# A change to a kernel

A Trainium2 kernel in raw Bass. Each change is traced through the code before it is run; then its result is given, and at the end why.

## The inputs

From the reference program:

~~~python
kernel_name = 'mk_gnn_preln_d4_gnn_r64_c1bc0d'
~~~

The reference program's inputs, by name, type and shape:

~~~text
x: float32 [100000, 128]
src: int32 [25000]
dst: int32 [25000]
edge_attr_128: float32 [25000, 128]
edge_type_9: int32 [25000]
L0_gnn_W_neigh1: float32 [128, 128]
L0_gnn_W_self1: float32 [128, 128]
L0_gnn_b_self1: float32 [128]
L0_gnn_W_neigh2: float32 [128, 128]
L0_gnn_W_self2: float32 [128, 128]
L0_gnn_b_self2: float32 [128]
L0_gnn_W_neigh3: float32 [128, 128]
L0_gnn_W_self3: float32 [128, 128]
L0_gnn_b_self3: float32 [128]
L1_gnn_W_O: float32 [128, 128]
L1_gnn_b_O: float32 [128]
L1_gnn_W_I: float32 [128, 128]
L1_gnn_b_I: float32 [128]
L1_gnn_W_S: float32 [128, 128]
L1_gnn_b_S: float32 [128]
L1_gnn_gamma: float32 [128]
L1_gnn_beta: float32 [128]
L2_gnn_W_msg: float32 [128, 128]
L2_gnn_b_msg: float32 [128]
L2_gnn_edge_embed: float32 [9, 128]
L2_gnn_W_ih: float32 [384, 128]
L2_gnn_W_hh: float32 [384, 128]
L2_gnn_b_ih: float32 [384]
L2_gnn_b_hh: float32 [384]
L3_gnn_W: float32 [128, 128]
L3_gnn_b: float32 [128]
~~~

## The kernel

This version passes the check below. Parts that the changes do not touch are left out, as marked.

~~~python
from contextlib import ExitStack
import concourse.bass as bass
from concourse import mybir
F32 = mybir.dt.float32
BF16 = mybir.dt.bfloat16
I32 = mybir.dt.int32
ALU = mybir.AluOpType
ACT = mybir.ActivationFunctionType
AX = mybir.AxisListType
D = 128
TILE = 4
ROWS = TILE * 128
EP = 125
EG = TILE * EP
# ... lines 15 to 17 left out
def sweep(eng, first, n, last, body, unroll=4, back=3, ahead=3, special=1):
# ... lines 19 to 23 left out
        for first, n, last, _, body in parts:
# ... lines 25 to 35 left out
def slot_value(g, s, slots=4):
# ... lines 37 to 39 left out
        self.nc, self.ctx, self.N, self.E = nc, ctx, N, E
    def sb(self, name, shape, dt=F32):
        return self.ctx.enter_context(self.nc.sbuf_tensor(name, shape, dt))
    def sem(self, name):
        return self.ctx.enter_context(self.nc.semaphore(name))
# ... lines 45 to 49 left out
def load_weights(nc, m, a):
# ... lines 51 to 77 left out
    raw = early.enter_context(nc.sbuf_tensor("weights_raw", [128, len(mats), D], F32))
# ... lines 79 to 102 left out
        def _(pool):
            nc.gpsimd.memset(m.ident[:], 0.0).then_inc(s_ms, 1)
            nc.gpsimd.memset(m.ones[:], 1.0).then_inc(s_ms, 1)
            nc.gpsimd.memset(m.col["eps"], LN_EPS).then_inc(s_ms, 1)
            nc.gpsimd.memset(m.minus_half[:], -0.5).then_inc(s_ms, 1)
            nc.gpsimd.iota(ids[:], [[0, 1]], base=0, channel_multiplier=1, allow_small_or_imprecise_dtypes=True).then_inc(s_ms, 1)
            pool.wait_ge(s_ms, 5)
            nc.gpsimd.affine_select(out=m.ident[:], in_=m.ident[:], compare_op=ALU.not_equal, fill=1.0, base=0,
                                    pattern=[[-1, 128]], channel_multiplier=1).then_inc(s_id, 1)
        @block.tensor
        def _(pe):
            pe.wait_ge(s_id, 1)
            pe.wait_ge(s_in, 16 * (len(mats) + len(cols) + 4))
            for k in range(len(mats)):
                if k >= 8:
                    pe.wait_ge(s_c, k - 7)
                nc.tensor.transpose(m.bank[k % 8][:, 0:128], raw[:, k, :], m.ident[:]).then_inc(s_t, 1)
# ... lines 120 to 132 left out
                    nc.vector.tensor_tensor(rest[k + 1][:], rest[k][:], piece[k][:], ALU.subtract).then_inc(s_b, 1)
# ... lines 134 to 140 stand in the diff
        return [self.sb(f"{name}_{k}", shape, dt) for k in range(count)]
    def sem(self, name):
        self.used.append(self.m.nc.alloc_semaphore(f"{self.name}_{name}"))
        return self.used[-1]
# ... lines 145 to 152 left out
class Flow:
# ... lines 154 to 162 left out
            self.wait(sem, g + 1)
# ... lines 164 to 171 stand in the diff
            eng.wait_ge(sems[v], per * len(range(v, n, 4)))
class DenseFirst:
    def __init__(self, nc, m, a, P, first_group, n):
        N = m.N
        x_dram = a["x"]
        sb, groups = P.sb, -(-N // ROWS)
        last_chunk = first_group + n == groups
        x = [sb(f"x{k}", [128, TILE, D]) for k in range(4)]
        xb = [sb(f"xb{k}", [128, TILE, D]) for k in range(4)]
# ... lines 181 to 193 left out
        s_x = P.sems("d1_x_in")
# ... lines 195 to 346 left out
                        last = nc.tensor.matmul(pG[:, j * D:(j + 1) * D], hT[q][:, j * 128:(j + 1) * 128], m.w["S"],
                                                start=True, stop=True)
# ... lines 349 to 363 left out
def beside(nc, m, a, P, chunk, sync=None, vector=None, gpsimd=None, tensor=None, sync_once=None, sync_end=None, vector_end=None,
           gpsimd_end=None):
# ... lines 366 to 372 left out
        def _(sp):
            if sync_once:
                sync_once(sp)
            sweeps(sp, dense.sync, sync)
            dense.stored(sp)
            if sync_end:
                sync_end(sp)
        @block.vector
        def _(dve):
            sweeps(dve, dense.vector, vector)
            if vector_end:
                vector_end(dve)
        @block.scalar
        def _(act):
            sweeps(act, dense.scalar, None)
        @block.gpsimd
        def _(pool):
            sweeps(pool, dense.gpsimd, gpsimd)
            if gpsimd_end:
                gpsimd_end(pool)
        @block.tensor
        def _(pe):
            sweeps(pe, dense.tensor, tensor)
def order_edges(nc, m, a):
    E = m.E
    T = E // EP
    n = T // TILE
    SPAN = E // EP
    PIECE = E // 5
# ... lines 402 to 409 stand in the diff
        b, blate = P.sb("borders", [EP - 1, 2], I32), P.sb("border_descents", [EP - 1, 1])
        total, flag = P.sb("descents_of_row", [EP, 1]), P.sb("unsorted", [1, 1], I32)
        s_d, s_v, s_t, s_c = P.sem("keys"), P.sem("dve"), P.sem("pe"), P.sem("copied")
        with nc.Block() as block:
            @block.sync
            def _(sp):
                sp.dma_start(d[:], a["dst"].rearrange("(p t) -> p t", p=EP)).then_inc(s_d, 16)
                sp.dma_start(b[:], a["dst"][SPAN - 1:SPAN - 1 + (EP - 1) * SPAN].rearrange("(p t) -> p t", t=SPAN)[:, 0:2]).then_inc(s_d, 16)
                for k in ("dst", "src", "edge_type_9"):
                    sp.dma_start(m.edge[k].rearrange("(p t) -> p t", p=EP), a[k].rearrange("(p t) -> p t", p=EP)).then_inc(s_c, 16)
# ... lines 420 to 425 stand in the diff
                dve.wait_ge(s_d, 32)
# ... lines 427 to 434 left out
            def _(pe):
                pe.wait_ge(s_v, 3)
                nc.tensor.matmul(m.bank[0][0:1, 0:1], total[:], m.ones[0:EP, 0:1], start=True, stop=False)
                nc.tensor.matmul(m.bank[0][0:1, 0:1], blate[:], m.ones[0:EP - 1, 0:1], start=False, stop=True).then_inc(s_t, 1)
        unsorted = nc.values_load(flag[0:1, 0:1], min_val=0, max_val=1)
        keys, less = P.sb("all_keys", [EP, E]), P.sb("less", [EP, PIECE])
# ... lines 441 to 445 left out
        idx = P.sb("idx", [EP, TILE], I32)
        word = {k: P.sb("words_" + k, [EP, TILE], I32) for k in tables}
        ea = P.sb("ea", [EP, TILE, D])
        s_l, s_r, s_k, s_p, s_q, s_a, s_e, s_o = (P.sem("r_" + k) for k in ("cols", "raw", "keys", "ones", "rank", "all", "ea", "out"))
        s_w = P.sem("r_words")
        with nc.Block() as block:
# ... lines 452 to 458 stand in the diff
                        if c:
                            sp.wait_ge(s_k, c)
# ... lines 461 to 514 left out
def edges_setup(nc, m, a):
    N, E = m.N, m.E
    T = E // EP
    TC = T // 2
# ... lines 519 to 521 left out
    m.T, m.TC = T, TC
    m.kext = m.sb("dst_keys", [128, T])
    m.inv_d = m.sb("inverse_degree_dst", [128, T])
    m.inv_s = m.sb("inverse_degree_src", [128, T])
# ... lines 526 to 528 left out
    m.csrc = m.sb("src_keys", [EP, T])
    m.ccorr = m.sb("edges_in_other_tiles", [EP, T])
    m.before = m.sb("before", [EP, TILE, EG])
# ... lines 532 to 536 left out
    m.i_dstf = m.sb("i_dstf", [EP, T], I32)
    m.i_tb = m.sb("i_tb", [EP, T], I32)
# ... lines 539 to 549 stand in the diff
    m.KS = nc.dram_tensor("keys_src", [T, EP], F32, kind="Internal").ap()
    m.KT = nc.dram_tensor("keys_type", [T, EP], F32, kind="Internal").ap()
    NODES = nc.dram_tensor("degree_and_position", [LOW * NH, 2], F32, kind="Internal").ap()
    keep = ExitStack()
    def sb(name, shape, dt=F32):
        return keep.enter_context(nc.sbuf_tensor("es_" + name, shape, dt))
# ... lines 556 to 568 left out
    ccorr, before = m.ccorr, m.before
    csrc = m.csrc
    total = sb("total", [EP, T])
    t1, t2, t3 = (sb(k, [EP, T]) for k in ("t1", "t2", "t3"))
    posf, epos = sb("posf", [EP, T]), sb("epos", [EP, T])
# ... lines 574 to 585 left out
    s_p, s_v, s_t, s_st = m.sem("es_pool"), m.sem("es_dve"), m.sem("es_pe"), m.sem("es_out")
# ... lines 587 to 590 left out
    with nc.Block() as block:
        @block.sync
        def _(sp):
# ... lines 594 to 602 left out
            for c in range(2):
                for k, table in ((0, m.KD), (1, m.KS), (2, m.KT)):
                    sp.dma_start(table[c * TC:(c + 1) * TC, :], rf[k][c][:]).then_inc(s_st, 16)
            sp.wait_ge(s_st, 16 * 6)
        @block.gpsimd
# ... lines 608 to 615 stand in the diff
            nc.gpsimd.memset(m.kext[:], -5.0).then_inc(s_p, 1)
            nc.gpsimd.memset(m.inv_d[:], 0.0).then_inc(s_p, 1)
            nc.gpsimd.memset(m.ind[:], 0.0).then_inc(s_p, 1)
            pool.wait_ge(s_p, 9)
            for c in range(TILE):
                nc.gpsimd.affine_select(out=before[:, c, :], in_=before[:, c, :], compare_op=ALU.is_gt, fill=0.0,
                                        base=c * EP, pattern=[[-1, EG]], channel_multiplier=1).then_inc(s_p, 1)
# ... lines 623 to 777 left out
        beside(nc, m, a, P, 0, gpsimd=store_positions, gpsimd_end=lambda pool: finish(pool, s_pg, n, 64), sync_once=fill,
               sync_end=lambda sp: sp.wait_ge(s_ext, 16 * 3))
    with Phase(m, "lookup") as P:
        s_i2, s_lk, s_cp, s_f = P.sem("idx"), P.sems("got"), P.sem("copied"), P.sem("table_rows")
# ... lines 782 to 805 left out
        beside(nc, m, a, P, 1, vector=copy, vector_end=table_rows, gpsimd=look_up)
# ... lines 807 to 813 left out
def scatter(nc, pool, f, index, idx, s_idx, i, u, table, rows, landed, add=False):
# ... lines 815 to 822 left out
def value_tiles(m, i):
    return m.VT[bass.ds(i * TILE * 128, TILE * 128), :].rearrange("(c p) f -> p c f", p=128)
# ... lines 825 to 828 left out
        last = nc.tensor.matmul(m.bank[7][:, bass.ds((i * TILE + c) * 2, 2)], V[0:EP, c, :],
                                m.ind[0:EP, bass.ds(i * TILE + c, 1), :].rearrange("p a k -> p (a k)"),
                                start=True, stop=True, skip_group_check=True)
    return last
def share_segments(nc, m, name):
    TC, T = m.TC, m.T
# ... lines 835 to 838 left out
        s_hl, s_t, s_x, s_m, s_r, s_out = (P.sem(k) for k in ("hl", "turned", "rows", "summed", "shared", "out"))
# ... lines 840 to 866 left out
            def _(sp):
                table = m.VT.rearrange("(t p) f -> t p f", p=128)
                for k in range(2):
                    for c in range(2):
                        sp.wait_ge(s_r, 2 * k + c + 1)
                        sp.dma_start(table[c * TC:(c + 1) * TC, EP + k, :], R[k][c][:]).then_inc(s_out, 16)
                sp.wait_ge(s_out, 64)
class Norm:
    def __init__(self, nc, m, P, tiles, name="ln"):
# ... lines 876 to 882 left out
    def stats(self, dve, f, i, v, rows, np_=EP):
# ... lines 884 to 891 left out
    def root(self, f, i, v, np_=EP):
# ... lines 893 to 895 left out
    def finish(self, f, i, v, np_=EP):
# ... lines 897 to 902 left out
    def relu(self, out, rows, v, first=0, np_=EP):
# ... lines 904 to 908 left out
def edges_start(nc, m, a):
# ... lines 910 to 922 stand in the diff
        s_is, s_id, s_gs, s_gd = P.sem("idx_s"), P.sem("idx_d"), P.sems("got_src"), P.sems("got_dst")
        s_xo, s_vo, s_ho, s_1o, s_2o = (P.sems(k) for k in ("xd_out", "v_out", "hd_out", "a1_out", "a2_out"))
# ... lines 925 to 930 stand in the diff
                def body(i, u, has):
                    f = Flow(pool, has, m)
                    f.after(s_h, i - 4)
                    f.landed(s_xo, i - 4, u)
                    gather(nc, pool, f, m.i_src, idx_s, s_is, i, u, a["x"], xs, s_gs)
                    gather(nc, pool, f, m.i_dst, idx_d, s_id, i, u, a["x"], xd, s_gd)
                sweep(pool, 0, n, n - 1, body, back=4, ahead=0, special=0)
            @block.sync
            def _(sp):
                def load(f, i, u):
                    if f.has(i - 4):
# ... lines 942 to 960 stand in the diff
                        sp.dma_start(turned(m.HDa, i - 2), hdT[v][:]).then_inc(s_ho[v], 16)
# ... lines 962 to 972 stand in the diff
                sp.dma_start(m.inv_d[EP + 1:EP + 2, :], m.inv_d[EP - 1:EP, :]).then_inc(s_ext, 16)
                sp.wait_ge(s_ext, 32)
                for sems in (s_xo, s_vo, s_ho, s_1o, s_2o):
                    finish(sp, sems, n)
            @block.vector
            def _(dve):
                def body(i, u, has):
# ... lines 980 to 986 left out
                    if has(i):
# ... lines 988 to 991 left out
# ... lines 992 to 1000 stand in the diff
                        f.after(s_T, i - 2)
                        f.landed(s_ho, i - 6, v)
# ... lines 1003 to 1084 left out
                sweep(pe, 0, n, n + 4, body, back=6, ahead=0, special=0)
# ... lines 1086 to 1095 stand in the diff
    for c in range(TILE):
# ... lines 1097 to 1120 stand in the diff
                def load(f, i, u):
                    sum_loads(sp, m, f, i, u, V, krow, s_V, s_k, s_sel, s_agg)
                    f.after(s_m, i - 4)
                    sp.dma_start(h[u][:], turned(H_in, i)).then_inc(s_h[u], 16)
                def body(i, u, has):
# ... lines 1126 to 1128 left out
                    if has(i - 3):
                        v = (u - 3) % 4
# ... lines 1131 to 1137 stand in the diff
            @block.vector
# ... lines 1139 to 1185 left out
                sweep(pe, 0, n, n + 1, body, back=4, ahead=0, special=0)
# ... lines 1187 to 1194 stand in the diff
                f.landed(s_vo, i - 4, u)
# ... lines 1196 to 1198 left out
        def sync(sp):
            def body(i, u, has):
                if has(i - 1):
# ... lines 1202 to 1208 stand in the diff
                if has(i - 1):
                    f = Flow(pe, has)
                    f.landed(s_g, i - 1, u - 1, 64)
                    first_last_sums(nc, m, V[(u - 1) % 4], i - 1).then_inc(s_hl, 1)
            return 1, n, n, 0, body
        beside(nc, m, a, P, chunk, sync=sync, gpsimd=gpsimd, tensor=tensor, sync_end=lambda sp: finish(sp, s_vo, n))
    share_segments(nc, m, f"G{k}_shared")
# ... lines 1216 to 1230 stand in the diff
                def load(f, i, u):
                    sum_loads(sp, m, f, i, u, V, krow, s_V, s_k, s_sel, s_agg)
# ... lines 1233 to 1246 stand in the diff
                        sp.dma_start(turned(m.HDb, i - 5), h1T[v][:]).then_inc(s_To[v], 16)
# ... lines 1248 to 1329 left out
                sweep(pe, 0, n, n + 3, body, back=6, ahead=0, special=0)
# ... lines 1331 to 1340 stand in the diff
                def body(i, u, has):
                    f = Flow(pool, has, m)
                    f.after(s_h, i - 4)
                    gather(nc, pool, f, m.i_src2, idx, s_i, i, u, m.XH, x, s_g)
                sweep(pool, 0, n, n - 1, body, back=4, ahead=0, special=0)
            @block.sync
# ... lines 1347 to 1353 stand in the diff
                        load(f, i + 3, (u + 3) % 4)
# ... lines 1355 to 1361 stand in the diff
            @block.vector
# ... lines 1363 to 1391 left out
            def _(pe):
                def body(i, u, has):
                    f = Flow(pe, has)
                    f.after(s_v, i)
                    first_last_sums(nc, m, V[u], i).then_inc(s_hl, 1)
                sweep(pe, 0, n, n - 1, body, back=4, ahead=0, special=0)
    share_segments(nc, m, "G3_shared")
# ... lines 1399 to 1405 stand in the diff
        s_sel, s_agg, s_ac, s_m, s_g, s_i = (P.sem(x) for x in ("sel", "agg", "aggcopy", "m", "g", "idx"))
        with nc.Block() as block:
            @block.sync
            def _(sp):
                def body(i, u, has):
                    f = Flow(sp, has)
                    sum_loads(sp, m, f, i, u, V, krow, s_V, s_k, s_sel, s_agg)
                    f.after(s_m, i - 4)
                    sp.dma_start(h[u][:], turned(m.HDb, i)).then_inc(s_h[u], 16)
                sweep(sp, 0, n, n - 1, body, back=4, ahead=0, special=0)
            @block.gpsimd
            def _(pool):
                def body(i, u, has):
                    f = Flow(pool, has, m)
                    f.after(s_g, i)
                    f.landed(s_sc, i - 4, u, 64)
                    scatter(nc, pool, f, m.i_dst2f1, idx, s_i, i, u, m.XH, g, s_sc)
                sweep(pool, 0, n, n - 1, body, back=4, ahead=0, special=0)
                finish(pool, s_sc, n, 64)
# ... lines 1425 to 1437 left out
            def _(act):
                def body(i, u, has):
                    f = Flow(act, has)
                    f.after(s_m, i)
                    f.landed(s_sc, i - 4, u, 64)
                    nc.scalar.activation(g[u][:], m.bank[2 + u % 2][0:EP, :].rearrange("p (c f) -> p c f", c=TILE), ACT.Copy,
                                         scale=1.0 / 3.0).then_inc(s_g, 1)
                sweep(act, 0, n, n - 1, body, back=4, ahead=0, special=0)
            @block.tensor
            def _(pe):
                def body(i, u, has):
# ... lines 1449 to 1452 left out
                    if has(i - 1):
# ... lines 1454 to 1457 left out
                        for c in range(TILE):
                            cs, o = slice(c * EP, (c + 1) * EP), m.bank[2 + v % 2][0:EP, c * D:(c + 1) * D]
                            nc.tensor.matmul(o, h[v][:, cs], m.w["S"], start=True, stop=False)
                            last = nc.tensor.matmul(o, agg[v][:, cs], m.w["O"], start=False, stop=True)
                        last.then_inc(s_m, 1)
                sweep(pe, 0, n, n, body, back=4, ahead=0, special=0)
# ... lines 1464 to 1490 stand in the diff
                def body(i, u, has):
                    f = Flow(dve, has)
                    f.landed(s_k, i, u)
# ... lines 1494 to 1500 stand in the diff
                        f.landed(s_e, i, u)
                        f.after(s_m, i - 4)
                        nc.vector.tensor_tensor(val[u][:], r[u][:], ea[u][:], ALU.subtract).then_inc(s_v, 1)
# ... lines 1504 to 1549 left out
            def _(pool):
                def body(i, u, has):
                    f = Flow(pool, has, m)
                    f.after(s_o, i)
                    f.landed(s_sc, i - 4, u, 64)
                    scatter(nc, pool, f, index, idx, s_i, i, u, table, out, s_sc, add=True)
                sweep(pool, 0, n, n - 1, body, back=4, ahead=0, special=0)
                finish(pool, s_sc, n, 64)
def batch_norm(nc, m, a):
    N = m.N
# ... lines 1560 to 1570 left out
            def _(sp):
                def body(i, u, has):
                    f = Flow(sp, has)
                    f.after(s_T, i - 4)
                    rows, q = rows_of(i)
                    sp.dma_start(g[u][0:q], rows).then_inc(s_in[u], 16)
                sweep(sp, 0, n, n - 1, body, back=4, ahead=0, special=1)
# ... lines 1578 to 1618 left out
            def _(act):
                act.wait_ge(s_v, 1)
                nc.scalar.activation(c[:, 0:1], mv[:, 1:2], ACT.Sqrt, bias=m.col["eps"]).then_inc(s_a, 1)
def messages(nc, m, a):
# ... lines 1623 to 1635 stand in the diff
                def body(i, u, has):
                    f = Flow(pool, has, m)
                    f.after(s_x2, i - 4)
                    gather(nc, pool, f, m.i_src, idx, s_i, i, u, m.XG, x, s_g)
                sweep(pool, 0, n, n - 1, body, back=4, ahead=0, special=0)
            @block.sync
            def _(sp):
                def load(f, i, u):
                    f.after(s_one, i - 4)
                    keys = m.KT.rearrange("t p -> (t p)")[bass.ds(i * EG, EG)].rearrange("(a n) -> a n", a=1)
                    sp.dma_start(trow[u][:], keys.to_broadcast([3 * TYPES, EG])).then_inc(s_ty[u], 16)
                def body(i, u, has):
                    f = Flow(sp, has)
                    if has(i + 3):
# ... lines 1650 to 1656 stand in the diff
# ... lines 1657 to 1723 left out
def gru(nc, m, a, sparse):
    N = m.N
    np_, W = (EP, EG) if sparse else (128, ROWS)
    n = m.T // TILE if sparse else -(-N // ROWS)
    span = W // TILE
    with Phase(m, "B5" if sparse else "P3") as P:
# ... lines 1730 to 1736 stand in the diff
        rs, nb = P.slots("rs", [np_, TILE]), P.slots("nb", [np_, TILE])
        s_x, s_o = P.sems("x_in"), P.sems("out")
# ... lines 1739 to 1741 left out
        bR, bZ, bN = (m.bank[2:3], m.bank[3:4], m.bank[4:5]) if sparse else (m.bank[2:4], m.bank[4:6], m.bank[6:8])
# ... lines 1743 to 1749 stand in the diff
            s_V, s_k = P.sems("V"), P.sems("k")
            s_sel, s_agg, s_ac, s_i = (P.sem(k) for k in ("sel", "agg", "aggcopy", "idx"))
        rows = lambda w: w[0:np_, :].unsqueeze(1).to_broadcast([np_, TILE, D])
        def base_of(g):
# ... lines 1754 to 1759 stand in the diff
                def load(f, i, u):
                    if sparse:
                        sum_loads(sp, m, f, i, u % 4, V, krow, s_V, s_k, s_sel, s_agg)
                    else:
                        f.after(s["x2"], i - 4)
                        sp.dma_start(x[u % 4][:], m.XG[bass.ds(base_of(i), ROWS), :].rearrange("(p j) f -> p j f", j=TILE))\
                          .then_inc(s_x[u % 4], 16)
                def body(i, u, has):
# ... lines 1768 to 1770 left out
                    if has(i - 8):
# ... lines 1772 to 1778 stand in the diff
                                         out[v][lo:128]).then_inc(s_o[v], 16)
# ... lines 1780 to 1800 left out
                            nc.gpsimd.tensor_tensor(xb[v % 2][:], x[v][:, :, 0:D], rows(m.Brow), ALU.add).then_inc(s["xb"], 1)
# ... lines 1802 to 1824 left out
                            nc.vector.tensor_tensor(xb[v % 2][:], x[v][:, :, 0:D], rows(m.Brow), ALU.add).then_inc(s["xb"], 1)
# ... lines 1826 to 1828 left out
                        nc.vector.tensor_tensor(x2[u][:], t[v % 2][:], xb[v % 2][:], ALU.add).then_inc(s["x2"], 1)
# ... lines 1830 to 1940 left out
# ... lines 1941 to 1951 stand in the diff
                def body(i, u, has):
                    f = Flow(pool, has, m)
                    f.landed(s_x, i, u)
                    scatter(nc, pool, f, m.i_dstf, idx, s_i, i, u, m.out, x, s_sc)
                sweep(pool, 0, n, n - 1, body, back=4, ahead=0, special=0)
                finish(pool, s_sc, n, 64)
            @block.sync
            def _(sp):
# ... lines 1960 to 1973 stand in the diff
# ... lines 1974 to 2025 left out
def network(nc, m, a):
    with ExitStack() as ctx:
        m.ctx = ctx
        m.bank = [ctx.enter_context(nc.psum_tensor(f"bank{k}", [128, 512], F32)) for k in range(8)]
# ... lines 2030 to 2032 left out
# ... lines 2033 to 2041 stand in the diff
# ... lines 2042 to 2049 left out
def kernel(**inputs):
# ... lines 2051 to 2059 left out
    N, E = arrays["x"].shape[0], arrays["src"].shape[0]
# ... lines 2061 to 2065 left out
~~~

## The check

Each version is built for the chip and then run in the instruction-level simulator with its race detector on. The run must end, and the outputs must be finite and agree with the reference within bounds. A version can fail by a data race, a semaphore race, a deadlock, NaN or inf, wrong values, a read of memory that it has not written, or a refusal by the build. The simulator fills memory that was never written with NaN and refuses most reads of bytes that still belong to an earlier tile. The race detector takes semaphore waits and drains, with what follows from them, as order. Queue order serves between TensorE's matmuls and transposes, except in the row-tile case below; on another engine it does not order a compute instruction's write after an earlier compute instruction's read, whatever the distance. It also counts as data races, when nothing orders them, two engines on one PSUM bank and 32-partition quadrant, reads included; two matmuls from different row tiles of one tiling mode into one bank and quadrant; and two Pool instructions in which different Q7 cores both read or both write the same 16 partitions, the cores being counted from each operand's start partition. A wait on an engine's compute instruction covers its earlier compute instructions. Most reads of SBUF or PSUM bytes last written under another tensor's name are refused, padding included.

## Change 1, to the kernel above

~~~diff
--- before.py
+++ after.py
@@ -134,7 +134,7 @@
     early.close()
 class Phase:
     def __init__(self, m, name):
-        self.m, self.name, self.stack, self.used = m, name, ExitStack(), []
+        self.m, self.name, self.stack, self.used, self.padded = m, name, ExitStack(), [], []
     def sb(self, name, shape, dt=F32):
         return self.stack.enter_context(self.m.nc.sbuf_tensor(f"{self.name}_{name}", shape, dt))
     def slots(self, name, shape, dt=F32, count=4):
@@ -164,8 +164,23 @@
     def landed(self, sems, g, v, per=16):
         if self.has(g):
             self.wait(sems[v % 4], (g - v % 4) * (per // 4) + per)
+def edge_slots(P, *names):
+    whole = [P.slots(name, [128, TILE, D]) for name in names]
+    P.padded += [t for w in whole for t in w]
+    return [x for w in whole for x in (w, [t[0:EP] for t in w])]
+def clear_pads(nc, P):
+    s_pad = P.sem("pads")
+    with nc.Block() as block:
+        @block.vector
+        def _(dve):
+            for t in P.padded:
+                nc.vector.memset(t[96:128], 0.0).then_inc(s_pad, 1)
+            dve.wait_ge(s_pad, len(P.padded))
 def edge_rows(table, i):
-    return table[bass.ds(i * EG, EG), :].rearrange("(c p) f -> p c f", p=EP)
+    return table[bass.ds(i * ROWS, ROWS), :].rearrange("(c p) f -> p c f", p=128)
+def attr_rows(m, i):
+    rows = m.edge["ea"][bass.ds(i * EG, EG), :]
+    return bass.AP(rows.tensor, rows.offset, [[D, 128], [EP * D, TILE], [1, D]])
 def finish(eng, sems, n, per=16):
     for v in range(4):
         if len(range(v, n, 4)):
@@ -402,8 +417,8 @@
     COPIES = 10
     tables = {k: nc.dram_tensor("sorted_" + k, [E, 1], I32, kind="Internal").ap() for k in ("dst", "src", "edge_type_9")}
     m.edge = {k: t.rearrange("e o -> (e o)") for k, t in tables.items()}
-    m.edge["ea"] = nc.dram_tensor("sorted_edge_attr", [E, D], F32, kind="Internal").ap()
-    m.ea_copied = 16 * COPIES
+    m.edge["ea"] = nc.dram_tensor("sorted_edge_attr", [E + 128 - EP, D], F32, kind="Internal").ap()
+    m.ea_copied = 16 * (COPIES + 1)
     m.s_ea = m.nc.alloc_semaphore("edge_attr_copied")
     with Phase(m, "order") as P:
         d, late = P.sb("keys", [EP, SPAN], I32), P.sb("descents", [EP, SPAN])
@@ -420,6 +435,7 @@
                 for k in range(COPIES):
                     r = slice(k * E // COPIES, (k + 1) * E // COPIES)
                     sp.dma_start(m.edge["ea"][r, :], a["edge_attr_128"][r, :]).then_inc(m.s_ea, 16)
+                sp.dma_start(m.edge["ea"][E:, :], a["edge_attr_128"][0:128 - EP, :]).then_inc(m.s_ea, 16)
                 sp.wait_ge(s_c, 48)
             @block.vector
             def _(dve):
@@ -452,7 +468,7 @@
             @block.sync
             def _(sp):
                 with sp.If(unsorted > 0):
-                    sp.wait_ge(m.s_ea, 16 * COPIES)
+                    sp.wait_ge(m.s_ea, m.ea_copied)
                     for k in tables:
                         sp.dma_start(cols[k][:], a[k].rearrange("(p t) -> p t", p=EP)).then_inc(s_l, 16)
                     for c in range(5):
@@ -539,11 +555,11 @@
     m.i_src2f1 = m.sb("i_src2f1", [EP, T], I32)
     m.i_srcf = m.sb("i_srcf", [EP, T], I32)
     m.VT = nc.dram_tensor("values", [T * 128, D], F32, kind="Internal").ap()
-    m.XD = nc.dram_tensor("x_of_dst", [E, D], F32, kind="Internal").ap()
-    m.H1 = nc.dram_tensor("h1_of_dst", [E, D], F32, kind="Internal").ap()
-    m.LT = nc.dram_tensor("leaving_values", [E, D], F32, kind="Internal").ap()
-    m.TB1 = nc.dram_tensor("layer1_rows", [2 * E, D], F32, kind="Internal").ap()
-    m.TB2 = nc.dram_tensor("layer2_rows", [2 * E, D], F32, kind="Internal").ap()
+    m.XD = nc.dram_tensor("x_of_dst", [T * 128, D], F32, kind="Internal").ap()
+    m.H1 = nc.dram_tensor("h1_of_dst", [T * 128, D], F32, kind="Internal").ap()
+    m.LT = nc.dram_tensor("leaving_values", [T * 128, D], F32, kind="Internal").ap()
+    m.TB1 = nc.dram_tensor("layer1_rows", [2 * T * 128, D], F32, kind="Internal").ap()
+    m.TB2 = nc.dram_tensor("layer2_rows", [2 * T * 128, D], F32, kind="Internal").ap()
     m.HDa = nc.dram_tensor("hidden_a", [T // TILE * 128, EG], F32, kind="Internal").ap()
     m.HDb = nc.dram_tensor("hidden_b", [T // TILE * 128, EG], F32, kind="Internal").ap()
     m.KD = nc.dram_tensor("keys_dst", [T, EP], F32, kind="Internal").ap()
@@ -608,8 +624,8 @@
         def _(pool):
             nc.gpsimd.memset(ri[3][0][0:1, :], -1).then_inc(s_p, 1)
             nc.gpsimd.memset(nodes[:], -1.0).then_inc(s_ms, 1)
-            nc.gpsimd.iota(posf[:], [[EP, T]], base=0, channel_multiplier=1, allow_small_or_imprecise_dtypes=True).then_inc(s_p, 1)
-            nc.gpsimd.iota(epos[:], [[EP, T]], base=E, channel_multiplier=1, allow_small_or_imprecise_dtypes=True).then_inc(s_p, 1)
+            nc.gpsimd.iota(posf[:], [[128, T]], base=0, channel_multiplier=1, allow_small_or_imprecise_dtypes=True).then_inc(s_p, 1)
+            nc.gpsimd.iota(epos[:], [[128, T]], base=T * 128, channel_multiplier=1, allow_small_or_imprecise_dtypes=True).then_inc(s_p, 1)
             nc.gpsimd.iota(io_lo[:], [[1, LOW]], base=0, channel_multiplier=0, allow_small_or_imprecise_dtypes=True).then_inc(s_p, 1)
             nc.gpsimd.iota(io_hi[:], [[1, NH]], base=0, channel_multiplier=0, allow_small_or_imprecise_dtypes=True).then_inc(s_p, 1)
             nc.gpsimd.memset(before[:], 1.0).then_inc(s_p, 1)
@@ -910,13 +926,13 @@
     n, E = m.T // TILE, m.E
     with Phase(m, "A") as P:
         idx_s, idx_d = P.slots("idx_s", [EP, TILE], I32), P.slots("idx_d", [EP, TILE], I32)
-        xs, xd = P.slots("x_src", [EP, TILE, D]), P.slots("x_dst", [EP, TILE, D])
-        hs, hd = P.slots("h_src", [EP, TILE, D]), P.slots("h_dst", [EP, TILE, D])
+        xs, hd = P.slots("x_src", [EP, TILE, D]), P.slots("h_dst", [EP, TILE, D])
+        xd_whole, xd, hs_whole, hs = edge_slots(P, "x_dst", "h_src")
         hsT, hdT = P.slots("h_srcT", [128, EG]), P.slots("h_dstT", [128, EG])
         a1T, a2T = P.slots("a1T", [128, EG]), P.slots("a2T", [128, EG])
-        a1, a2 = P.slots("a1", [EP, TILE, D]), P.slots("a2", [EP, TILE, D])
+        a1_whole, a1, a2_whole, a2 = edge_slots(P, "a1", "a2")
         ln = Norm(nc, m, P, 2 * TILE)
-        krow, srow, hits = P.slots("krow", [EP, EG]), P.slots("srow", [EP, EG]), P.sb("hits", [EP, TILE, EG])
+        krow, srow, hits = P.slots("krow", [128, EG]), P.slots("srow", [128, EG]), P.sb("hits", [EP, TILE, EG])
         khits = P.sb("khits", [EP, EG])
         within, seen, total, t2, t3 = (P.sb(k, [EP, m.T]) for k in ("within", "seen", "total", "t2", "t3"))
         s_kr, s_sr, s_c, s_fin, s_ext = P.sems("krow"), P.sems("srow"), P.sem("counts"), P.sem("finish"), P.sem("ext")
@@ -925,6 +941,7 @@
         s_h, s_T, s_hsT, s_hdT, s_hl = (P.sem(k) for k in ("h", "T", "hsT", "hdT", "firstlast"))
         s_m1, s_a1T, s_m2, s_a2T, s_b1, s_a1, s_b2, s_a2 = (P.sem(k) for k in ("m1", "a1T", "m2", "a2T", "b1", "a1", "b2", "a2"))
         bS, bD, b1, b2, r1, r2 = m.bank[0:6]
+        clear_pads(nc, P)
         with nc.Block() as block:
             @block.gpsimd
             def _(pool):
@@ -942,19 +959,19 @@
                         f.wait(s_c, (i - 3) * 2 * TILE)
                     kd = m.KD.rearrange("t p -> (t p)")[bass.ds(i * EG, EG)].rearrange("(a n) -> a n", a=1)
                     ks = m.KS.rearrange("t p -> (t p)")[bass.ds(i * EG, EG)].rearrange("(a n) -> a n", a=1)
-                    sp.dma_start(krow[u][:], kd.to_broadcast([EP, EG])).then_inc(s_kr[u], 16)
-                    sp.dma_start(srow[u][:], ks.to_broadcast([EP, EG])).then_inc(s_sr[u], 16)
+                    sp.dma_start(krow[u][:], kd.to_broadcast([128, EG])).then_inc(s_kr[u], 16)
+                    sp.dma_start(srow[u][:], ks.to_broadcast([128, EG])).then_inc(s_sr[u], 16)
                 def body(i, u, has):
                     f = Flow(sp, has)
                     if has(i + 3):
                         load(f, i + 3, (u + 3) % 4)
                     if has(i):
                         f.landed(s_gd, i, u, 64)
-                        sp.dma_start(edge_rows(m.XD, i), xd[u][:]).then_inc(s_xo[u], 16)
+                        sp.dma_start(edge_rows(m.XD, i), xd_whole[u][:]).then_inc(s_xo[u], 16)
                     if has(i - 1):
                         v = (u - 1) % 4
                         f.after(s_h, i - 1)
-                        sp.dma_start(value_tiles(m, i - 1)[0:EP], hs[v][:]).then_inc(s_vo[v], 16)
+                        sp.dma_start(value_tiles(m, i - 1), hs_whole[v][:]).then_inc(s_vo[v], 16)
                     if has(i - 2):
                         v = (u - 2) % 4
                         f.after(s_hdT, i - 2)
@@ -962,11 +979,11 @@
                     if has(i - 4):
                         v = u
                         f.after(s_a1, i - 4)
-                        sp.dma_start(edge_rows(m.TB1[E:2 * E, :], i - 4), a1[v][:]).then_inc(s_1o[v], 16)
+                        sp.dma_start(edge_rows(m.TB1[m.T * 128:2 * m.T * 128, :], i - 4), a1_whole[v][:]).then_inc(s_1o[v], 16)
                     if has(i - 5):
                         v = (u - 5) % 4
                         f.after(s_a2, i - 5)
-                        sp.dma_start(edge_rows(m.TB2[E:2 * E, :], i - 5), a2[v][:]).then_inc(s_2o[v], 16)
+                        sp.dma_start(edge_rows(m.TB2[m.T * 128:2 * m.T * 128, :], i - 5), a2_whole[v][:]).then_inc(s_2o[v], 16)
                 sweep(sp, -3, n, n + 4, body, back=5, ahead=3, special=0)
                 sp.wait_ge(s_fin, 6)
                 sp.dma_start(m.inv_d[EP:EP + 1, :], m.inv_d[0:1, :]).then_inc(s_ext, 16)
@@ -992,9 +1009,9 @@
                         for c in range(TILE):
                             t = bass.ds(i * TILE + c, 1)
                             cs, e = slice(c * EP, (c + 1) * EP), (c + 1) * EP
-                            nc.vector.tensor_scalar(khits[:, cs], krow[u][:, cs], m.kext[0:EP, t], None, ALU.is_equal, ALU.add,
+                            nc.vector.tensor_scalar(khits[:, cs], krow[u][0:EP, cs], m.kext[0:EP, t], None, ALU.is_equal, ALU.add,
                                                     accum_out=within[:, t]).then_inc(s_c, 1)
-                            nc.vector.scalar_tensor_tensor(hits[:, c, 0:e], srow[u][:, 0:e], m.csrc[:, t], m.before[:, c, 0:e],
+                            nc.vector.scalar_tensor_tensor(hits[:, c, 0:e], srow[u][0:EP, 0:e], m.csrc[:, t], m.before[:, c, 0:e],
                                                            ALU.is_equal, ALU.mult, accum_out=seen[:, t]).then_inc(s_c, 1)
                     if has(i - 2):
                         v = (u - 2) % 4
@@ -1086,10 +1103,10 @@
     share_segments(nc, m, "A_shared")
 def sum_loads(sp, m, f, i, u, V, krow, s_V, s_k, s_sel, s_agg):
     f.after(s_agg, i - 4)
-    sp.dma_start(V[u][:], value_tiles(m, i)[0:EP + 2]).then_inc(s_V[u], 16)
+    sp.dma_start(V[u][:], value_tiles(m, i)).then_inc(s_V[u], 16)
     f.after(s_sel, i - 4)
     keys = m.KD.rearrange("t p -> (t p)")[bass.ds(i * EG, EG)].rearrange("(a n) -> a n", a=1)
-    sp.dma_start(krow[u][:], keys.to_broadcast([EP + 2, EG])).then_inc(s_k[u], 16)
+    sp.dma_start(krow[u][:], keys.to_broadcast([128, EG])).then_inc(s_k[u], 16)
 def selectors(nc, m, f, i, u, krow, S, s_k, s_sel, s_agg, mean=True):
     f.landed(s_k, i, u)
     f.after(s_agg, i - 4)
@@ -1097,24 +1114,26 @@
         t = bass.ds(i * TILE + c, 1)
         cs = slice(c * EP, (c + 1) * EP)
         if mean:
-            last = nc.vector.tensor_scalar(S[u][:, cs], krow[u][:, cs], m.kext[0:EP + 2, t], m.inv_d[0:EP + 2, t], ALU.is_equal, ALU.mult)
+            last = nc.vector.tensor_scalar(S[u][:, cs], krow[u][0:EP + 2, cs], m.kext[0:EP + 2, t], m.inv_d[0:EP + 2, t], ALU.is_equal, ALU.mult)
         else:
-            last = nc.vector.tensor_scalar(S[u][:, cs], krow[u][:, cs], m.kext[0:EP + 2, t], None, ALU.is_equal)
+            last = nc.vector.tensor_scalar(S[u][:, cs], krow[u][0:EP + 2, cs], m.kext[0:EP + 2, t], None, ALU.is_equal)
     last.then_inc(s_sel, 1)
 def add_up(nc, m, f, i, u, V, S, bank, s_V, s_sel, s_agg):
     f.landed(s_V, i, u)
     f.after(s_sel, i)
     for c in range(TILE):
         cs = slice(c * EP, (c + 1) * EP)
-        last = nc.tensor.matmul(bank[:, cs], V[u][:, c, :], S[u][:, cs], start=True, stop=True)
+        last = nc.tensor.matmul(bank[:, cs], V[u][0:EP + 2, c, :], S[u][:, cs], start=True, stop=True)
     last.then_inc(s_agg, 1)
 def layer(nc, m, k, H_in, H_out, table):
     n = m.T // TILE
     with Phase(m, f"B{k}") as P:
-        V, krow, S = P.slots("V", [EP + 2, TILE, D]), P.slots("krow", [EP + 2, EG]), P.slots("S", [EP + 2, EG])
-        h, agg, o, rows = P.slots("h", [128, EG]), P.slots("agg", [128, EG]), P.slots("o", [128, EG]), P.slots("rows", [EP, TILE, D])
+        V, krow, S = P.slots("V", [128, TILE, D]), P.slots("krow", [128, EG]), P.slots("S", [EP + 2, EG])
+        h, agg, o = P.slots("h", [128, EG]), P.slots("agg", [128, EG]), P.slots("o", [128, EG])
+        rows_whole, rows = edge_slots(P, "rows")
         s_V, s_k, s_h, s_oo, s_ro = (P.sems(x) for x in ("V", "k", "h", "o_out", "rows_out"))
         s_sel, s_agg, s_ac, s_m, s_o, s_T, s_r = (P.sem(x) for x in ("sel", "agg", "aggcopy", "m", "o", "T", "r"))
+        clear_pads(nc, P)
         with nc.Block() as block:
             @block.sync
             def _(sp):
@@ -1131,7 +1150,7 @@
                         f.after(s_o, i - 3)
                         sp.dma_start(turned(H_out, i - 3), o[v][:]).then_inc(s_oo[v], 16)
                         f.after(s_r, i - 3)
-                        sp.dma_start(edge_rows(table, i - 3), rows[v][:]).then_inc(s_ro[v], 16)
+                        sp.dma_start(edge_rows(table, i - 3), rows_whole[v][:]).then_inc(s_ro[v], 16)
                 sweep(sp, -3, n, n + 2, body, back=4, ahead=3, special=0)
                 finish(sp, s_oo, n)
                 finish(sp, s_ro, n)
@@ -1187,8 +1206,10 @@
 def take(nc, m, a, k, table, chunk):
     n = m.T // TILE
     with Phase(m, f"G{k}") as P:
-        idx, V = P.slots("idx", [EP, TILE], I32), P.slots("V", [EP, TILE, D])
+        idx = P.slots("idx", [EP, TILE], I32)
+        V_whole, V = edge_slots(P, "V")
         s_i, s_g, s_vo, s_hl = P.sem("idx"), P.sems("got"), P.sems("v_out"), P.sem("firstlast")
+        clear_pads(nc, P)
         def gpsimd(pool):
             def body(i, u, has):
                 f = Flow(pool, has, m)
@@ -1202,7 +1223,7 @@
                     f = Flow(sp, has)
                     v = (u - 1) % 4
                     f.landed(s_g, i - 1, v, 64)
-                    sp.dma_start(value_tiles(m, i - 1)[0:EP], V[v][:]).then_inc(s_vo[v], 16)
+                    sp.dma_start(value_tiles(m, i - 1), V_whole[v][:]).then_inc(s_vo[v], 16)
             return 1, n, n, 0, body
         def tensor(pe):
             def body(i, u, has):
@@ -1216,15 +1237,17 @@
 def third_layer(nc, m, a):
     n = m.T // TILE
     with Phase(m, "B3") as P:
-        V, krow, S = P.slots("V", [EP + 2, TILE, D]), P.slots("krow", [EP + 2, EG]), P.slots("S", [EP + 2, EG])
+        V, krow, S = P.slots("V", [128, TILE, D]), P.slots("krow", [128, EG]), P.slots("S", [EP + 2, EG])
         h, agg = P.slots("h", [128, EG]), P.slots("agg", [128, EG])
-        xd, xb, x1, h1 = (P.slots(x, [EP, TILE, D]) for x in ("xd", "xb", "x1", "h1"))
+        xb, x1 = (P.slots(x, [EP, TILE, D]) for x in ("xb", "x1"))
+        xd_whole, xd, h1_whole, h1 = edge_slots(P, "xd", "h1")
         h1T = P.slots("h1T", [128, EG])
         idx = P.slots("idx", [EP, TILE], I32)
         ln = Norm(nc, m, P, TILE)
         s_V, s_k, s_h, s_x, s_ho, s_To, s_sc = (P.sems(x) for x in ("V", "k", "h", "x", "h1_out", "h1T_out", "x1_out"))
         s_sel, s_agg, s_ac, s_m, s_xb, s_x1, s_h1, s_T, s_hT, s_i = \
             (P.sem(x) for x in ("sel", "agg", "aggcopy", "m", "xb", "x1", "h1", "T", "h1T", "idx"))
+        clear_pads(nc, P)
         with nc.Block() as block:
             @block.sync
             def _(sp):
@@ -1233,14 +1256,14 @@
                     f.after(s_m, i - 4)
                     sp.dma_start(h[u][:], turned(m.HDa, i)).then_inc(s_h[u], 16)
                     f.after(s_xb, i - 4)
-                    sp.dma_start(xd[u][:], edge_rows(m.XD, i)).then_inc(s_x[u], 16)
+                    sp.dma_start(xd_whole[u][:], edge_rows(m.XD, i)).then_inc(s_x[u], 16)
                 def body(i, u, has):
                     f = Flow(sp, has)
                     if has(i + 3):
                         load(f, i + 3, (u + 3) % 4)
                     if has(i - 4):
                         f.after(s_h1, i - 4)
-                        sp.dma_start(edge_rows(m.H1, i - 4), h1[u][:]).then_inc(s_ho[u], 16)
+                        sp.dma_start(edge_rows(m.H1, i - 4), h1_whole[u][:]).then_inc(s_ho[u], 16)
                     if has(i - 5):
                         v = (u - 5) % 4
                         f.after(s_hT, i - 5)
@@ -1331,10 +1354,12 @@
 def incoming(nc, m, a):
     n = m.T // TILE
     with Phase(m, "G3") as P:
-        idx, x, h, V, ea = P.slots("idx", [EP, TILE], I32), *(P.slots(k, [EP, TILE, D]) for k in ("x", "h", "V", "ea"))
+        idx, x, h = P.slots("idx", [EP, TILE], I32), *(P.slots(k, [EP, TILE, D]) for k in ("x", "h"))
+        V_whole, V, ea_whole, ea = edge_slots(P, "V", "ea")
         ln = Norm(nc, m, P, TILE)
         s_i, s_h, s_v, s_hl = (P.sem(k) for k in ("idx", "h", "v", "firstlast"))
         s_g, s_e, s_vo = (P.sems(k) for k in ("got", "ea", "v_out"))
+        clear_pads(nc, P)
         with nc.Block() as block:
             @block.gpsimd
             def _(pool):
@@ -1347,7 +1372,7 @@
             def _(sp):
                 def load(f, i, u):
                     f.after(s_v, i - 4)
-                    sp.dma_start(ea[u][:], edge_rows(m.edge["ea"], i)).then_inc(s_e[u], 16)
+                    sp.dma_start(ea_whole[u][:], attr_rows(m, i)).then_inc(s_e[u], 16)
                 def body(i, u, has):
                     f = Flow(sp, has)
                     if has(i + 3):
@@ -1355,7 +1380,7 @@
                     if has(i - 3):
                         v = (u - 3) % 4
                         f.after(s_v, i - 3)
-                        sp.dma_start(value_tiles(m, i - 3)[0:EP], V[v][:]).then_inc(s_vo[v], 16)
+                        sp.dma_start(value_tiles(m, i - 3), V_whole[v][:]).then_inc(s_vo[v], 16)
                 sp.wait_ge(m.s_ea, m.ea_copied)
                 sweep(sp, -3, n, n + 2, body, back=4, ahead=3, special=0)
                 finish(sp, s_vo, n)
@@ -1399,7 +1424,7 @@
 def outgoing_self(nc, m, a):
     n = m.T // TILE
     with Phase(m, "B4") as P:
-        V, krow, S = P.slots("V", [EP + 2, TILE, D]), P.slots("krow", [EP + 2, EG]), P.slots("S", [EP + 2, EG])
+        V, krow, S = P.slots("V", [128, TILE, D]), P.slots("krow", [128, EG]), P.slots("S", [EP + 2, EG])
         h, agg, g = P.slots("h", [128, EG]), P.slots("agg", [128, EG]), P.slots("g", [EP, TILE, D])
         idx = P.slots("idx", [EP, TILE], I32)
         s_V, s_k, s_h, s_sc = (P.sems(x) for x in ("V", "k", "h", "g_out"))
@@ -1464,27 +1489,28 @@
 def add_to_src(nc, m, name, load, table, index, weight=None):
     n = m.T // TILE
     with Phase(m, name) as P:
-        r = P.slots("r", [EP, TILE, D])
-        ea = P.slots("ea", [EP, TILE, D]) if weight else None
+        r_whole, r = edge_slots(P, "r")
+        ea_whole, ea = edge_slots(P, "ea") if weight else (None, None)
         val = P.slots("val", [EP, TILE, D]) if weight else r
         out = P.slots("out", [EP, TILE, D])
-        krow, eq = P.slots("srow", [EP, EG]), P.slots("eq", [EP, TILE, EG])
+        krow, eq = P.slots("srow", [128, EG]), P.slots("eq", [EP, TILE, EG])
         sumT = P.slots("sumT", [128, EG])
         idx = P.slots("idx", [EP, TILE], I32)
         s_l, s_e, s_k, s_sc = (P.sems(x) for x in ("r", "ea", "k", "out"))
         s_v, s_eq, s_m, s_sT, s_w, s_o, s_i = (P.sem(x) for x in ("val", "eq", "m", "sumT", "w", "o", "idx"))
+        clear_pads(nc, P)
         with nc.Block() as block:
             @block.sync
             def _(sp):
                 def body(i, u, has):
                     f = Flow(sp, has)
                     f.after(s_v if weight else s_m, i - 4)
-                    sp.dma_start(r[u][:], edge_rows(load, i)).then_inc(s_l[u], 16)
+                    sp.dma_start(r_whole[u][:], edge_rows(load, i)).then_inc(s_l[u], 16)
                     if weight:
-                        sp.dma_start(ea[u][:], edge_rows(m.edge["ea"], i)).then_inc(s_e[u], 16)
+                        sp.dma_start(ea_whole[u][:], attr_rows(m, i)).then_inc(s_e[u], 16)
                     Flow(sp, has, m).after(s_eq, i - 4)
                     keys = m.KS.rearrange("t p -> (t p)")[bass.ds(i * EG, EG)].rearrange("(a n) -> a n", a=1)
-                    sp.dma_start(krow[u][:], keys.to_broadcast([EP, EG])).then_inc(s_k[u], 16)
+                    sp.dma_start(krow[u][:], keys.to_broadcast([128, EG])).then_inc(s_k[u], 16)
                 sweep(sp, 0, n, n - 1, body, back=4, ahead=0, special=0)
             @block.vector
             def _(dve):
@@ -1494,7 +1520,7 @@
                     f.after(s_m, i - 4)
                     for c in range(TILE):
                         t = bass.ds(i * TILE + c, 1)
-                        last = nc.vector.tensor_scalar(eq[u][:, c, :], krow[u][:], m.csrc[:, t], m.inv_s[0:EP, t], ALU.is_equal, ALU.mult)
+                        last = nc.vector.tensor_scalar(eq[u][:, c, :], krow[u][0:EP], m.csrc[:, t], m.inv_s[0:EP, t], ALU.is_equal, ALU.mult)
                     last.then_inc(s_eq, 1)
                     if weight:
                         f.landed(s_l, i, u)
@@ -1623,13 +1649,15 @@
     n = m.T // TILE
     with Phase(m, "G4") as P:
         idx, x = P.slots("idx", [EP, TILE], I32), P.slots("x", [EP, TILE, 2 * D])
-        t, t2, x2, h, V = (P.slots(k, [EP, TILE, D]) for k in ("t", "t2", "x2", "h", "V"))
+        t, t2, x2, h = (P.slots(k, [EP, TILE, D]) for k in ("t", "t2", "x2", "h"))
+        V_whole, V = edge_slots(P, "V")
         hT, trow, one = P.slots("hT", [128, EG]), P.slots("types", [3 * TYPES, EG]), P.slots("onehot", [3 * TYPES, EG], BF16)
         ln = Norm(nc, m, P, TILE)
         s_i, s_t, s_x2, s_h, s_T, s_hT, s_m, s_one, s_v, s_hl = \
             (P.sem(k) for k in ("idx", "t", "x2", "h", "T", "hT", "m", "onehot", "v", "firstlast"))
         s_g, s_ty, s_vo = (P.sems(k) for k in ("got", "types", "v_out"))
         rows = lambda r: r[0:EP, :].unsqueeze(1).to_broadcast([EP, TILE, D])
+        clear_pads(nc, P)
         with nc.Block() as block:
             @block.gpsimd
             def _(pool):
@@ -1650,7 +1678,7 @@
                         load(f, i + 3, (u + 3) % 4)
                     if has(i - 4):
                         f.after(s_v, i - 4)
-                        sp.dma_start(value_tiles(m, i - 4)[0:EP], V[u][:]).then_inc(s_vo[u], 16)
+                        sp.dma_start(value_tiles(m, i - 4), V_whole[u][:]).then_inc(s_vo[u], 16)
                 sweep(sp, -3, n, n + 3, body, back=4, ahead=3, special=0)
                 finish(sp, s_vo, n)
             @block.vector
@@ -1730,7 +1758,9 @@
         x = P.slots("x", [np_, TILE, 2 * D])
         xb, t, h = (P.slots(k, [np_, TILE, D], count=2) for k in ("xb", "gA", "h"))
         x2 = P.slots("x2", [np_, TILE, D], count=8)
-        out = P.slots("out", [np_, TILE, D])
+        out_whole = P.slots("out", [128, TILE, D])
+        out = [o[0:np_] for o in out_whole]
+        P.padded += out_whole
         hT, r, z, rn, nT, dT, q, hn = (P.slots(k, [128, W], count=4 if k in ("hT", "z", "n") else 2)
                                        for k in ("hT", "r", "z", "rn", "n", "d", "q", "hnew"))
         st, mv, ve = P.slots("st", [np_, TILE, 6]), P.slots("mv", [np_, TILE, 2]), P.slots("ve", [np_, TILE])
@@ -1743,7 +1773,7 @@
         bI, bA = m.bank[5:7]
         B = len(bR)
         if sparse:
-            V, krow, S = (P.slots("V", [EP + 2, TILE, D]), P.slots("krow", [EP + 2, EG]), P.slots("S", [EP + 2, EG]))
+            V, krow, S = (P.slots("V", [128, TILE, D]), P.slots("krow", [128, EG]), P.slots("S", [EP + 2, EG]))
             agg, idx = P.slots("agg", [128, EG]), P.slots("idx", [EP, TILE], I32)
             hnm = P.slots("rnm", [128, W], count=2)
             s["t2"] = P.sem("t2")
@@ -1754,6 +1784,8 @@
             return min(g * ROWS, N - ROWS) if isinstance(g, int) else g * ROWS
         special = 0 if sparse else 1
         per = 64 if sparse else 16
+        if sparse:
+            clear_pads(nc, P)
         with nc.Block() as block:
             @block.sync
             def _(sp):
@@ -1772,7 +1804,7 @@
                         v = u % 4
                         f.after(s["fin"], i - 8)
                         if sparse:
-                            sp.dma_start(edge_rows(m.XD, i - 8), out[v][:]).then_inc(s_o[v], 16)
+                            sp.dma_start(edge_rows(m.XD, i - 8), out_whole[v][:]).then_inc(s_o[v], 16)
                         else:
                             lo = ((n - 1) * ROWS - (N - ROWS)) // TILE if isinstance(i, int) and i - 8 == n - 1 else 0
                             sp.dma_start(m.out[bass.ds(base_of(i - 8) + lo * TILE, ROWS - lo * TILE), :].rearrange("(p j) f -> p j f", j=TILE),
@@ -1941,11 +1973,13 @@
 def leaving(nc, m, a):
     n = m.T // TILE
     with Phase(m, "O1") as P:
-        idx, x, h, L = P.slots("idx", [EP, TILE], I32), *(P.slots(k, [EP, TILE, D]) for k in ("x", "h", "L"))
+        idx, h = P.slots("idx", [EP, TILE], I32), P.slots("h", [EP, TILE, D])
+        x_whole, x, L_whole, L = edge_slots(P, "x", "L")
         hT = P.slots("hT", [128, EG])
         ln = Norm(nc, m, P, TILE)
         s_i, s_h, s_T, s_hT, s_m, s_l = (P.sem(k) for k in ("idx", "h", "T", "hT", "m", "l"))
         s_x, s_lo, s_sc = (P.sems(k) for k in ("x", "l_out", "x3_out"))
+        clear_pads(nc, P)
         with nc.Block() as block:
             @block.gpsimd
             def _(pool):
@@ -1960,14 +1994,14 @@
                 def load(f, i, u):
                     f.after(s_h, i - 4)
                     f.landed(s_sc, i - 4, u, 64)
-                    sp.dma_start(x[u][:], edge_rows(m.XD, i)).then_inc(s_x[u], 16)
+                    sp.dma_start(x_whole[u][:], edge_rows(m.XD, i)).then_inc(s_x[u], 16)
                 def body(i, u, has):
                     f = Flow(sp, has)
                     if has(i + 3):
                         load(f, i + 3, (u + 3) % 4)
                     if has(i - 4):
                         f.after(s_l, i - 4)
-                        sp.dma_start(edge_rows(m.LT, i - 4), L[u][:]).then_inc(s_lo[u], 16)
+                        sp.dma_start(edge_rows(m.LT, i - 4), L_whole[u][:]).then_inc(s_lo[u], 16)
                 sweep(sp, -3, n, n + 3, body, back=4, ahead=3, special=0)
                 finish(sp, s_lo, n)
             @block.vector
@@ -2033,9 +2067,9 @@
         order_edges(nc, m, a)
         edges_setup(nc, m, a)
         edges_start(nc, m, a)
-        layer(nc, m, 1, m.HDa, m.HDb, m.TB1[0:m.E, :])
+        layer(nc, m, 1, m.HDa, m.HDb, m.TB1[0:m.T * 128, :])
         take(nc, m, a, 1, m.TB1, 2)
-        layer(nc, m, 2, m.HDb, m.HDa, m.TB2[0:m.E, :])
+        layer(nc, m, 2, m.HDb, m.HDa, m.TB2[0:m.T * 128, :])
         take(nc, m, a, 2, m.TB2, 3)
         third_layer(nc, m, a)
         incoming(nc, m, a)
~~~

### Trace

1. Hunks in order.
 - `Phase` gains the list `padded`.
 - `edge_slots` makes [128, TILE, D] slots plus `t[0:EP]` views; `clear_pads` zeroes partitions 96:128; `edge_rows` steps 128 rows; `attr_rows` is a hand-built access pattern.
 - `sorted_edge_attr` grows by 3 rows, with an eleventh copy on `m.s_ea`.
 - XD, H1, LT, TB1 and TB2 become T*128 or 2*T*128 rows; `posf` and `epos` are renumbered.
 - Phase A pads `xd`, `hs`, `a1`, `a2`, `krow`, `srow`. `sum_loads`, `selectors`, `add_up` take 128-partition V and krow.
 - B1/B2, G1/G2, B3, G3, B4, `add_to_src`, G4, B5 and O1 get whole slots.
 - `network` slices TB1 and TB2 at T*128.

2. Slot pairing. `edge_slots(P, "x_dst", "h_src")` gives w0, view0, w1, view1, matching `xd_whole, xd, hs_whole, hs`. The pairs `a1/a2`, `xd/h1`, `V/ea` and `x/L` match too. With weight absent, `(None, None)` unpacks and `val` is the view `r`, as needed for a 125-row operand. A view is an access pattern, and the printed uses slice it further, as `value_tiles(m, i)[0:EP]` was sliced before. An operand starting at partition 0 with 125 partitions is unchanged.

3. Does padding cost SBUF? A [125, 4, 128] F32 slot takes 4*128*4 = 2048 bytes per partition, and so does a [128, 4, 128] slot. `krow` stays at 500*4 = 2000 bytes. Bytes are reserved on all partitions, so the footprint does not grow; no sum is needed.

4. `clear_pads`: `nc.vector.memset(t[96:128], 0.0).then_inc(s_pad, 1)`. It starts at a quadrant boundary and covers 32 partitions in SBUF, legal for VectorE. Phase A has 4 names times 4 slots = 16 increments and `dve.wait_ge(s_pad, 16)`. One engine increments and the wait is for the full sum, so no partial value meets it. The memset also covers rows 96 to 124, which later gathers write. Are those ordered? The memset completes before DVE leaves its block, and the data traffic is in the following `nc.Block()`. The block's closing join is not printed, and this step rests on it.

5. Who writes the pads before a whole store reads them? For `sp.dma_start(edge_rows(m.XD, i), xd_whole[u][:])`, rows 0:125 come from the gather, awaited by `f.landed(s_gd, i, u, 64)`, and rows 125:128 from the memset under the same tensor name. `hs_whole` waits on `s_h`, `a1_whole` on `s_a1`, `a2_whole` on `s_a2`. The compute views stop at 125, so reuse of a slot leaves its pads zero and no WAR on them arises. For `V_whole` in G1, G2, G3, G4, `rows_whole`, `h1_whole`, `L_whole` and `out_whole` in B5, each is in `P.padded` and `clear_pads` runs. In the dense GRU the list is filled but not cleared; there `np_` is 128 and the finish writes the whole slot. That closes the NaN question for stores.

6. Tables read whole. i = 0 uses XD rows 0 to 511; i = 1 uses 512 to 1023; the last trip starts at (n-1)*512 and ends at T*128-1. `table[...]rearrange("(c p) f -> p c f", p=128)` gives [128, 4, 128], equal to the slot. XD is filled by A before B3 reads, and by B5 before O1. H1 and LT are filled through `h1_whole` and `L_whole`. Every pad row is zero, so the loads into `xd_whole`, `x_whole` and `r_whole` read written DRAM.

7. VT. `value_tiles(m, i)` has 128 rows per tile, and `sum_loads` now reads row 127, formerly never written. Writers are A, `take`, `incoming` and `messages`; all four store `value_tiles(...)` whole, so row 127 is zero. The same stores put zeros in rows 125 and 126. Can those erase the shared rows? The stores finish first (`finish(sp, s_vo, n)`), then `share_segments` writes `EP + k`. The order holds. `add_up` uses `V[u][0:EP + 2, c, :]` against S with 127 partitions, so row 127 never enters a sum.

8. `krow` as [128, EG]: the broadcast fills all 128 rows. Readers take `krow[u][0:EP, cs]`, `srow[u][0:EP, 0:e]`, `krow[u][0:EP + 2, cs]` or `krow[u][0:EP]`, matching 125 or 127 outputs. The waits `s_kr`, `s_sr`, `s_k` are unchanged at 16 per load.

9. `attr_rows`: the base is row i*500, with steps D for p, 125*D for c, 1 for f. Element (p, c) is row i*500 + 125c + p. For p up to 124 that is the old row. At the last trip with c = 3, p = 127 the row is E-125+127 = E+2; the tensor has E+3 rows, so it is in bounds. Rows E to E+2 come from the new copy of `a["edge_attr_128"][0:3]`. A source that names rows twice is allowed: the Trainium skill's DMA page says a source may repeat. Does `rows.offset` keep a loop register when `i` is dynamic? The slice is made first and its offset is passed on; no printed line shows a separate dynamic field. This cannot be closed fully.

10. `m.s_ea`: ten copies plus one give 176; `m.ea_copied = 16 * (COPIES + 1)` is 176. Both printed waits use it, in the unsorted branch and before the `incoming` sweep, and 176 requires all eleven. `add_to_src` comes with a later phase. The unsorted branch's rewrite of rows 0 to E-1 is in left-out lines and sits behind that wait.

11. Indices. Edge (p, t) is stored at row 128t + p: `edge_rows` puts tile i, column c, partition p at i*512 + 128c + p, with t = 4i + c. `posf` from `[[128, T]]` with channel multiplier 1 matches, and `epos` with base T*128 matches the upper half `m.TB1[m.T * 128:2 * m.T * 128, :]`. The lower half goes to `layer` as `m.TB1[0:m.T * 128, :]`. The computation of `i_tb` from these is left out; nothing printed uses E as an offset there. A hidden E would break values, but the rows printed agree.

12. DMA order. Slot reloads keep their old guards: `f.after(s_xb, i - 4)`, `f.after(s_v, i - 4)`, and in O1 also `f.landed(s_sc, i - 4, u, 64)`. Enlarging to 128 rows adds only pad bytes, touched by the memset one block earlier and by the guarded DMAs. Store counts remain 16 per transfer, so `finish` totals are unchanged.

13. Weighing. No certain fault was found. The riskiest new access is the whole load and store of pad rows, above all VT row 127, closed by the four whole stores after `clear_pads`. Remaining doubts are the dynamic offset in `attr_rows` and unseen users of the old numbering; both would show as wrong values. The forecast is a pass.

Verdict before the run: it passes the check (chance of passing: 78 in 100).

### Result

The version passed the check. It also gave the right result on a Trainium2 chip.

## Why change 1 passed

A near version read memory that it had not written, or went out of bounds:

~~~text
RuntimeError: Attempt to read data for sbuf tensor A_x_dst_0 (id: 229) accessed memory that's partially uninitialized
~~~

From that version to this one (the hunks that bear on the fault; 9 others are left out):

~~~diff
--- before.py
+++ after.py
@@ -135,5 +135,5 @@
 class Phase:
     def __init__(self, m, name):
-        self.m, self.name, self.stack, self.used = m, name, ExitStack(), []
+        self.m, self.name, self.stack, self.used, self.padded = m, name, ExitStack(), [], []
     def sb(self, name, shape, dt=F32):
         return self.stack.enter_context(self.m.nc.sbuf_tensor(f"{self.name}_{name}", shape, dt))
@@ -167,5 +167,14 @@
 def edge_slots(P, *names):
     whole = [P.slots(name, [128, TILE, D]) for name in names]
+    P.padded += [t for w in whole for t in w]
     return [x for w in whole for x in (w, [t[0:EP] for t in w])]
+def clear_pads(nc, P):
+    s_pad = P.sem("pads")
+    with nc.Block() as block:
+        @block.vector
+        def _(dve):
+            for t in P.padded:
+                nc.vector.memset(t[96:128], 0.0).then_inc(s_pad, 1)
+            dve.wait_ge(s_pad, len(P.padded))
 def edge_rows(table, i):
     return table[bass.ds(i * ROWS, ROWS), :].rearrange("(c p) f -> p c f", p=128)
@@ -933,4 +942,5 @@
         s_m1, s_a1T, s_m2, s_a2T, s_b1, s_a1, s_b2, s_a2 = (P.sem(k) for k in ("m1", "a1T", "m2", "a2T", "b1", "a1", "b2", "a2"))
         bS, bD, b1, b2, r1, r2 = m.bank[0:6]
+        clear_pads(nc, P)
         with nc.Block() as block:
             @block.gpsimd
~~~

The easiest place to break is the first whole-slot store, `sp.dma_start(edge_rows(m.XD, i), xd_whole[u][:])`. It reads 128 partitions, while the gather fills the view `xd`, partitions 0 to 124. Partitions 125 to 127 have one other possible writer: `nc.vector.memset(t[96:128], 0.0)` in `clear_pads`. A start at 96 also covers 96 to 124, which the later gather writes.

The near version lacks `P.padded`, `clear_pads` and its calls. The simulator then refused a read of `A_x_dst_0` as "partially uninitialized". That is slot 0 of `x_dst` in phase A, so the pads were the unwritten part; the store of `xd_whole[0]` is the likely reader. The check's rule decides it: most reads of memory that was never written fail, this one included.

In this version `P.padded` takes every slot from `edge_slots`. In phase A that is 4 names times 4 slots, 16 memsets, and `dve.wait_ge(s_pad, len(P.padded))` waits for all 16 before the data block. The same zeros travel through XD, H1, LT, TB1, TB2 and VT, so the widened loads read written rows. `attr_rows` ends at row E + 2, inside the E + 3 rows that the eleventh copy completes. This version passed in the simulator and gave the right result on the chip.

The trace in hindsight. The forecast was right. Step 5 decided it: it named the memset as the writer of rows 125 to 127, under the same tensor name, before the whole store reads them.

The counts recompute: 2048 bytes per slot, 16 increments, 176 for `m.s_ea`, last row E + 2.

Step 4 rested on what is not printed: the block join. Step 5 guessed that the dense GRU fills its slot, step 10 that the sorted rewrite follows the wait, and step 11 left `i_tb` open. The pass settles the doubts over the dynamic offset in `attr_rows` and unseen users of the old numbering, for the inputs run.

To carry over. When a DMA is widened from 125 to 128 partitions while the gather or compute still writes 125, find the writer of the extra partitions, in SBUF and in each DRAM table, and the wait that puts it before the first whole read.
